# A change to a kernel

A Trainium2 kernel in raw Bass. Each change is traced through the code before it is run; then its result is given, and at the end why.

## The kernel

This version passes the check below. Lines that stand in the diff are not repeated here, as marked.

~~~python
from contextlib import ExitStack
import concourse.bass as bass
from concourse import mybir
ALU = mybir.AluOpType
ACT = mybir.ActivationFunctionType
# ... lines 6 to 16 stand in the diff
    K = D // P
    S = K * B
    HC = K // 2
    HS = S // 2
    TB = P // B
    NB = T // TB
# ... lines 23 to 33 stand in the diff
    with ExitStack() as ctx:
        def sb(name, shape, dt=F32):
            return ctx.enter_context(nc.sbuf_tensor(name, shape, dt))
        def psum(name):
            return ctx.enter_context(nc.psum_tensor(name, [P, 512], F32))
        ident = sb("ident", [P, P])
        w_in = sb("w_in", [P, GM, K, P])
        w_stage = sb("w_stage", [P, K, P])
        u_raw = sb("u_raw", [P, G, K, D])
        u_part = sb("u_part", [P, G, PARTS, K, D], F16)
        c_in = sb("c_in", [P, G, K, D])
        mlp_w = sb("mlp_w", [P, 2, K, D])
        mlp_wT = sb("mlp_wT", [P, 2, K, D])
        condT = sb("condT", [P, K, B])
        bias_in = sb("bias_in", [P, 5, K])
        mlp_pre = sb("mlp_pre", [P, 2, S])
        mlp_tanh = sb("mlp_tanh", [P, 2, S])
        mlp_sig = sb("mlp_sig", [P, 2, S])
        hidden = sb("hidden", [P, S])
        gate2 = sb("gate2", [P, S])
        v_raw = sb("v_raw", [P, G, S])
        v_bias = sb("v_bias", [P, GM, B])
        u_max = sb("u_max", [P, G])
        u_all = sb("u_all", [P, G])
        u_lim = sb("u_lim", [P, G])
        u_pow = sb("u_pow", [P, G])
# ... lines 60 to 66 stand in the diff
        xp = sb("xp", [P, GM, 2 * TB, 2, B])
# ... lines 68 to 114 stand in the diff
            xb = [x[bb].rearrange("(n t) d -> n t d", t=TB) for bb in range(B)]
            ob = [out[bb].rearrange("(n t) d -> n t d", t=TB) for bb in range(B)]
            def load_x(n):
                for bb in range(B):
                    sp.dma_start(x_tok[bb * TB:(bb + 1) * TB, :], xb[bb][n]).then_inc(s["x_in"], 16)
            def store_out(n):
                for bb in range(B):
                    sp.dma_start(ob[bb][n], o_tok[bb * TB:(bb + 1) * TB, :]).then_inc(s["out_st"], 16)
            for n, w in enumerate((W1, W2)):
                sp.dma_start(mlp_w[:, n], chunked(w)).then_inc(s["ld_mlp"], 16)
            for k in range(K):
                sp.dma_start(condT[:, k, :], cond[:, k * P:(k + 1) * P].rearrange("b p -> p b"),
                             allow_slow_non_contiguous=True).then_inc(s["ld_misc"], 16)
            for n, v in enumerate((b1, b2, b_r, b_z, b)):
                sp.dma_start(bias_in[:, n, :], v.rearrange("(c p) -> p c", p=P),
                             allow_slow_non_contiguous=True).then_inc(s["ld_misc"], 16)
            load_x(0)
            for n, w in enumerate(UG):
                sp.dma_start(u_raw[:, n], chunked(w)).then_inc(s["ld_u"], 16)
            for n, w in enumerate(WG):
                for m in range(K):
                    sp.dma_start(w_in[:, n * K + m], chunked(w)[:, :, m * P:(m + 1) * P]).then_inc(s["ld_w"], 16)
            for n, w in enumerate(CG):
                sp.dma_start(c_in[:, n], chunked(w)).then_inc(s["ld_c"], 16)
            sp.wait_ge(s["x_tr"], 1)
            load_x(1)
            sp.wait_ge(s["w_ok"], G)
            with sp.Fori(0, NB) as n:
                sp.wait_ge(s["x_tr"], sp.snap(n + 2))
                load_x(sp.snap((n + 2) % NB))
                with sp.Fori(0, GM) as i:
                    sp.wait_ge(s["proj_mm"], sp.snap(n * GM + i + 1))
                    sp.dma_start(w_stage[:, :, :], w_in[:, i]).then_inc(s["wst_in"], 16)
                sp.wait_ge(s["o_ev"], sp.snap(n + 1))
                store_out(sp.snap((n + (NB - 1)) % NB))
            sp.wait_ge(s["o_ev"], NB + 1)
            store_out(NB - 1)
            sp.wait_ge(s["x_in"], BYTES * (NB + 2))
            sp.wait_ge(s["out_st"], BYTES * (NB + 2))
        @block.gpsimd
        def _(pool):
            nc.gpsimd.memset(ident[:, :], 0.0).then_inc(s["ident_zero"], 1)
# ... lines 157 to 176 stand in the diff
        @block.tensor
        def _(pe):
            pe.wait_ge(s["ident_ok"], 1)
            for bank in ps_h:
                for q in range(4):
                    last = nc.tensor.matmul(bank[:, q * P:(q + 1) * P], ident[:, :], ident[:, :], start=(q == 0), stop=False,
                                            skip_group_check=True)
            last.then_inc(s["h_open"], 1)
            def transpose_block(bank, src):
                for c in range(K):
                    last = nc.tensor.transpose(bank[:, c * P:(c + 1) * P], src(c), ident[:, :])
                return last
            pe.wait_ge(s["ld_mlp"], 16 * 2)
            for n in range(2):
                for ki in range(K):
                    i = n * K + ki
                    if i >= 2:
                        pe.wait_ge(s["mlp_ev"], i - 1)
                    transpose_block((ps_x, ps_p)[i % 2],
                                    lambda c: mlp_w[:, n, c, ki * P:(ki + 1) * P]).then_inc(s["mlp_tr"], 1)
            pe.wait_ge(s["ld_misc"], 16 * (5 + K))
            pe.wait_ge(s["mlp_ev"], 2 * K)
            def small_product(bank, col, weight, rhs):
                for m in range(K):
                    for k in range(K):
# ... lines 202 to 210 stand in the diff
                return nc.tensor.matmul(bank[:, col:col + P], weight[:, k, :],
                                        y_next[:, k * B:(k + 1) * B, :].rearrange("p b t -> p (b t)"),
                                        start=(k == 0), stop=(k == K - 1))
# ... lines 214 to 233 stand in the diff
                end = (H_SLOT if g == H else SLOT) * m + WIDE
                to = bank[:, end - repeats * n * RUN:end].rearrange("p (r a c) -> p r a c", a=n, c=RUN)
                return nc.tensor.matmul(to[:, :, :, 0:run], u_part[:, g, part, k, gm * P:(gm + 1) * P],
                                        runs.unsqueeze(1).broadcast_to([P, repeats, n, run]),
                                        start=first and g != H, stop=False, skip_group_check=True)
# ... lines 239 to 245 stand in the diff
                    return last
                pe.wait_ge(s[src + "0"], t1)
                product(0, first, opens=True)
                product(1, first[:ahead], opens=True)
# ... lines 250 to 265 stand in the diff
                            pe.wait_ge(s["wst_in"], proj[0])
                            pe.wait_ge(s["y_ok"], proj[1])
                        if u < K:
                            last = projection(ps_p, 0, w_stage, u)
                        if u == K - 1:
                            last.then_inc(s["proj_mm"], 1)
                    if turn is not None and u == 0:
                        pe.wait_ge(s["x_in"], turn[0])
                        transpose_block(ps_x, lambda c: x_tok[:, c * P:(c + 1) * P]).then_inc(s["x_tr"], 1)
                    if turn is not None and u == 2:
# ... lines 276 to 282 stand in the diff
                steps(pe.snap(n * TB), TURN, turn=(pe.snap(n * BYTES + 2 * BYTES), nb))
                y_count = pe.snap(n * 2 + 4)
# ... lines 285 to 296 stand in the diff
            act.wait_ge(s["scale_ok"], 1)
            for g in range(G):
                A(u_part[:, g, 0], u_raw[:, g], ACT.Copy, scale=u_scale[:, g:g + 1]).then_inc(s["uhi"], 1)
            def seed(banks, g, at):
                if g == H:
# ... lines 302 to 324 stand in the diff
            def steps(t0, count, ring, turn=None, proj=None):
                for u in range(count):
                    t1 = act.snap(t0 + (u + 1))
                    if proj is not None and u == K:
                        act.wait_ge(s["proj_mm"], act.snap(proj[2] + 2))
                        store_projection(proj[0], proj[1], 0)
# ... lines 331 to 352 stand in the diff
                    if turn is not None and u in (1, 2):
                        act.wait_ge(s["o_sum"], act.snap(turn * 2 + (u - 2)))
                        A(y_cur[:, half[u - 1], :], y_next[:, half[u - 1], :], ACT.Copy).then_inc(s["y_copied"], 1)
                    if turn is not None and u == 3:
                        put_out(turn)
# ... lines 358 to 364 stand in the diff
                with act.Fori(0, GM) as i:
                    steps(act.snap(n * TB + i * BODY + TURN), BODY, act.snap((n % 2) * TB + i * BODY + TURN),
                          proj=(i, other, act.snap(n * GM + i)))
# ... lines 368 to 374 stand in the diff
            V = nc.vector
            for i in range(2 * K):
                dve.wait_ge(s["mlp_tr"], i + 1)
                V.tensor_copy(mlp_wT[:, i // K, i % K, :], (ps_x, ps_p)[i % 2][:, :]).then_inc(s["mlp_ev"], 1)
            dve.wait_ge(s["ld_misc"], 16 * (5 + K))
            def bcast(v):
                return v.unsqueeze(2).broadcast_to([P, K, B])
# ... lines 382 to 388 stand in the diff
                dve.wait_ge(s[nm + "_sig"], 1)
                if n == 0:
                    dve.wait_ge(s["mlp1_pre"], 1)
                    V.tensor_tensor(hidden[:, :], mlp_pre[:, 0, :], mlp_sig[:, 0, :], ALU.mult).then_inc(s["mlp1_h"], 1)
                else:
                    V.tensor_scalar(gate2[:, :], mlp_sig[:, 1, :], 2.0, None, ALU.add).then_inc(s["gate_ok"], 1)
            dve.wait_ge(s["ld_u"], 16 * G)
            for g in range(G):
                V.tensor_reduce(u_max[:, g:g + 1], u_raw[:, g].rearrange("p k n -> p (k n)"), AX_X, ALU.max,
                                apply_absolute_value=True).then_inc(s["umax_ok"], 1)
            mlp_layer(0)
            dve.wait_ge(s["uall_ok"], 1)
            V.tensor_scalar(u_lim[:, :], u_all[:, :], 1e-20, 1e20, ALU.max, ALU.min).then_inc(s["upow"], 1)
            dve.wait_ge(s["upow"], 1)
            V.tensor_scalar(u_pow[:, :].bitcast(I32), u_lim[:, :].bitcast(I32), EXP_MASK, None,
                            ALU.bitwise_and).then_inc(s["upow"], 1)
            dve.wait_ge(s["upow"], 2)
# ... lines 406 to 415 stand in the diff
            for g in range(G):
                wg = w_in[:, g * K:(g + 1) * K].rearrange("p m k n -> p (m k n)")
                V.tensor_scalar(wg, wg, pre_scale[:, g:g + 1], None, ALU.mult).then_inc(s["w_ok"], 1)
            mlp_layer(1)
            dve.wait_ge(s["gate_ok"], 1)
            def make_y(part, nb, n=None):
                dve.wait_ge(s["x_tr"], nb)
                if n is not None:
                    dve.wait_ge(s["y_copied"], dve.snap(n * 2 + (part + 1)))
                V.tensor_tensor(y_next[:, half[part], :], ps_x[:, :].rearrange("p (c t) -> p c t", t=TB)[:, half[part], :],
                                gate2[:, half[part]].unsqueeze(2).broadcast_to([P, HS, TB]), ALU.mult).then_inc(s["y_ok"], 1)
            for part in range(2):
                make_y(part, 1)
            for g in range(G):
                dve.wait_ge(s["uhi"], g + 1)
                flat = lambda a: a.rearrange("p k n -> p (k n)")
                V.scalar_tensor_tensor(flat(u_part[:, g, 1]), flat(u_raw[:, g]), u_scale[:, g:g + 1],
# ... lines 433 to 446 stand in the diff
                    V.tensor_tensor(xp[:, g * K:(g + 1) * K, 0:TB, 0, bb], src[:, :, :, bb],
                                    v_bias[:, g * K:(g + 1) * K, bb:bb + 1].broadcast_to([P, K, TB]),
# ... lines 449 to 504 stand in the diff
            def steps(t0, count, turn=None):
                for u in range(count):
                    state(dve.snap(t0 + (u + 1)))
                    gates(dve.snap(t0 + (u + 2)))
                    if turn is not None and u < 2:
                        make_out(u, turn[0])
                    if turn is not None and u >= 2:
                        make_y(u - 2, turn[2], turn[1])
            gates(1)
            with dve.Fori(0, NB) as n:
                other = dve.snap(((n + 1) % 2) * TB)
                steps(dve.snap(n * TB), TURN, turn=(other, n, dve.snap(n + 2)))
                with dve.Fori(0, GM) as i:
                    steps(dve.snap(n * TB + i * BODY + TURN), BODY)
            dve.wait_ge(s["copied"], 1)
            for part in range(2):
                make_out(part, (NB - 1) % 2 * TB)
_INS = ["x", "cond_1024", "L0_cond_W1", "L0_cond_b1", "L0_cond_W2", "L0_cond_b2",
        "L1_cond_W_z", "L1_cond_U_z", "L1_cond_C_z", "L1_cond_b_z",
        "L1_cond_W_r", "L1_cond_U_r", "L1_cond_C_r", "L1_cond_b_r",
        "L1_cond_W", "L1_cond_U", "L1_cond_C", "L1_cond_b"]
def kernel(**inputs):
    import numpy as _np
    import concourse.bacc as _bacc
    from concourse import mybir as _mybir
    from concourse.bass_utils import run_bass_kernel_spmd as _run
    nc = _bacc.Bacc("TRN2", target_bir_lowering=False, num_devices=1)
    arrays, args = {}, []
    for name in _INS:
        a = _np.ascontiguousarray(inputs[name])
        arrays[f"in_{name}"] = a
        args.append(nc.dram_tensor(f"in_{name}", a.shape, _mybir.dt.from_np(a.dtype), kind="ExternalInput").ap())
    shape = inputs["x"].shape
    args.append(nc.dram_tensor("out_dram", shape, _mybir.dt.float32, kind="ExternalOutput").ap())
    gru_kernel(nc, *args)
    r = _run(nc, [arrays], core_ids=[0])
    return r.results[0]["out_dram"]
~~~

## The check

Each version is built for the chip and then run in the instruction-level simulator with its race detector on. The run must end, and the outputs must be finite and agree with the reference within bounds. A version can fail by a data race, a semaphore race, a deadlock, NaN or inf, wrong values, a read of memory that it has not written, or a refusal by the build. The simulator fills memory that was never written with NaN and refuses most reads of bytes that still belong to an earlier tile.

## Change 1, to the kernel above

~~~diff
--- before.py
+++ after.py
@@ -6,11 +6,13 @@
 F32 = mybir.dt.float32
 F16 = mybir.dt.float16
 I32 = mybir.dt.int32
-AX_X = mybir.AxisListType.X
+AX_X, AX_XY = mybir.AxisListType.X, mybir.AxisListType.XY
 RMAX = bass.bass_isa.ReduceOp.max
 P = 128
 R, Z, H = 0, 1, 2
-H_SCALE = 2.0 ** 13
+PART_SCALE = 2.0 ** 13
+H_SCALE = 4.0
+TINY, HUGE = 1e-20, 1e20
 EXP_MASK = 0x7F800000
 def gru_kernel(nc, x, cond, W1, b1, W2, b2, W_z, U_z, C_z, b_z, W_r, U_r, C_r, b_r, W, U, C, b, out):
     B, T, D = x.shape
@@ -23,11 +25,12 @@
     G = 3
     GM = G * K
     PARTS = 2
-    ADDENDS = (2 * PARTS + 1, 2 * PARTS + 1, PARTS)
-    STEP, RUN, WIDE = 3, 12, 48
+    STREAMS = (PARTS, PARTS, 1)
+    STEP, HIGH, LOW, RUN, WIDE = 7, 2, 6, 24, 48
+    AGAIN = LOW - HIGH
     SLOT = WIDE + RUN
     PITCH = HS * STEP + RUN - B * STEP
-    KEEP, NEW = 0, PARTS
+    KEEP, NEW = 0, 1
     BODY = TB // GM
     TURN = TB - GM * BODY
     assert BODY > K and TURN >= 3
@@ -60,7 +63,7 @@
         u_inv = sb("u_inv", [P, G])
         u_scale = sb("u_scale", [P, G])
         pre_scale = sb("pre_scale", [P, G])
-        tanh_scale = sb("tanh_scale", [P, G])
+        act_scale = sb("act_scale", [P, G])
         x_tok = sb("x_tok", [P, D])
         y_next = sb("y_next", [P, S, TB])
         y_cur = sb("y_cur", [P, S, TB])
@@ -68,47 +71,45 @@
         hist = sb("hist", [P, S, 2 * TB])
         oT = sb("oT", [P, S, TB])
         o_tok = sb("o_tok", [P, D])
-        r_scan = sb("r_scan", [P, S, STEP])
-        n_scan = sb("n_scan", [P, S, STEP])
-        h_cur, z_mul = r_scan[:, :, STEP - 1], n_scan[:, :, STEP - 1]
-        z_keep = r_scan[:, :, 1]
-        h_part = sb("h_part", [P, 2 * 2 * PARTS * PITCH + RUN], F16)
-        rh_part = sb("rh_part", [P, 2 * PARTS * PITCH + RUN], F16)
+        h_fac, z_fac = (sb(f"{n}_fac", [P, S, STEP]) for n in "hz")
+        r_term, k_term, n_term = (sb(f"{n}_term", [P, S, STEP]) for n in "rkn")
+        UP_H, UP_N = PART_SCALE / H_SCALE, PART_SCALE / 2
+        ROUND_H, ROUND_N = (1.5 * 2.0 ** 23 * bound / 2 ** 11 for bound in (H_SCALE, 2.0))
+        h_cur, z_two, z_keep, cand = h_fac[:, :, 1], z_fac[:, :, 1], k_term[:, :, 0], n_term[:, :, 0]
+        h_part = sb("h_part", [P, 2 * PARTS * PITCH + RUN], F16)
+        rh_part = sb("rh_part", [P, 2 * PITCH + RUN], F16)
         th_z = sb("th_z", [P, S])
         keep = sb("keep", [P, S])
         zn = sb("zn", [P, S])
-        ps_z, ps_x, ps_o, ps_p = (psum(f"ps_{n}") for n in ("z", "x", "o", "p"))
-        pair_r, pair_h = (ctx.enter_context(nc.psum_tensor(f"pair_{n}", [P, 2, 512], F32)) for n in "rh")
-        ps_r, ps_h = ([pair[:, hf, :] for hf in range(2)] for pair in (pair_r, pair_h))
+        h_inv = sb("h_inv", [P, S])
+        ps_x, ps_p = (psum(f"ps_{n}") for n in "xp")
+        pair_r, pair_z, pair_h = (ctx.enter_context(nc.psum_tensor(f"pair_{n}", [P, 2, 512], F32)) for n in "rzh")
+        ps_r, ps_z, ps_h = ([pair[:, hf, :] for hf in range(2)] for pair in (pair_r, pair_z, pair_h))
         SUM = 256
         H_SLOT, H_SUM = 256, 128
-        def cols(bank, g, m0, m1):
-            runs = bank[:, SLOT * m0:SLOT * m1].rearrange("p (m a c) -> p m a c", c=RUN, m=m1 - m0)
-            return runs[:, :, SLOT // RUN - ADDENDS[g]:, STEP - 1:STEP * B:STEP]
+        def addends(banks):
+            runs = banks[:, 0:SLOT * HC].rearrange("p (m a c) -> p m a c", c=RUN, m=HC)[:, :, :, 0:B * STEP]
+            return runs.rearrange("p m a (b c) -> p m b a c", c=STEP)[:, :, :, :, HIGH:LOW + 1:AGAIN]
         def candidate_cols(banks):
-            runs = banks.rearrange("p (m c) -> p m c", c=H_SLOT)[:, :, WIDE - PARTS * RUN:WIDE]
-            return runs.rearrange("p m (a c) -> p m a c", c=RUN)[:, :, :, STEP - 1:STEP * B:STEP]
+            runs = banks.rearrange("p (m c) -> p m c", c=H_SLOT)[:, :, WIDE - RUN:WIDE - RUN + B * STEP]
+            return runs.rearrange("p m (b c) -> p m c b", c=STEP)[:, :, HIGH:LOW + 1:AGAIN]
         names = ("ld_misc ld_mlp ld_u ld_c ld_w ident_zero ident_ok "
                  "mlp_tr mlp_ev mlp1_mm mlp1_pre mlp1_th mlp1_sig mlp1_h mlp2_mm mlp2_pre mlp2_th mlp2_sig gate_ok "
                  "v_mm v_raw_ok v_ok umax_ok uall_ok upow scale_ok uhi u_ok w_ok "
                  "x_in x_tr y_ok y_copied proj0_mm proj0_ok wst_in proj_mm xp_ok o_sum o_tr o_ev out_st "
-                 "seed0 h_open h0_ready r0_mm r1_mm z_mm z_keep h_ok h0_mm h1_mm r0_sum r1_sum z_sum h0_sum h1_sum r0_th r1_th z_th h0_th h1_th "
-                 "rhi0 rhi1 rh0 rh1 khi keep_ok nhi0 nhi1 hs0 hs1 copied scan_zero rh_zero")
+                 "seed0 h_open h0_ready r0_mm r1_mm z0_mm z1_mm keep0 keep1 h_ok h0_mm h1_mm r0_sum r1_sum z0_sum z1_sum h0_sum h1_sum r0_in r1_in z0_th z1_th n0_in n1_in "
+                 "rh0 rh1 z0_two z1_two keep_ok inv_ok hs0 hs1 copied cleared")
         s = {n: ctx.enter_context(nc.semaphore("s_" + n)) for n in names.split()}
         block = ctx.enter_context(nc.Block())
         chunked = lambda w: w.rearrange("(c p) n -> p c n", p=P)
         kb = lambda a: a.rearrange("p (k b) -> p k b", b=B)
         UG, WG, CG = (U_r, U_z, U), (W_r, W_z, W), (C_r, C_z, C)
         half = (slice(0, HS), slice(HS, S))
-        by_half = lambda a: a.rearrange("p (h s) -> p h s", h=2)
-        def part_of(parts, count, hf, part):
+        def part_of(parts, count, hf, part=0):
             at = (hf * count + part) * PITCH
             return parts[:, at:at + HS * STEP]
-        def place(parts, count, hf, part, step=STEP - 1):
-            return part_of(parts, count, hf, part).rearrange("p (s c) -> p s c", c=STEP)[:, :, step]
-        def keep_place():
-            both = h_part[:, 0:2 * 2 * PARTS * PITCH].rearrange("p (h a s c) -> p h a s c", h=2, a=2 * PARTS, c=STEP)
-            return both[:, :, KEEP, 0:HS, STEP - 1]
+        both = lambda t: t[:, :, 0:AGAIN + 1:AGAIN]
+        twice = lambda a: a.unsqueeze(2).broadcast_to([P, a.shape[1], 2])
         BYTES = 16 * B
         @block.sync
         def _(sp):
@@ -157,20 +158,20 @@
             pool.wait_ge(s["ident_zero"], 1)
             nc.gpsimd.affine_select(out=ident[:, :], in_=ident[:, :], compare_op=ALU.not_equal, fill=1.0,
                                     base=0, pattern=[[-1, P]], channel_multiplier=1).then_inc(s["ident_ok"], 1)
-            nc.gpsimd.memset(r_scan[:, :, :], 0.0)
-            nc.gpsimd.memset(n_scan[:, :, :], 0.0)
-            nc.gpsimd.memset(rh_part[:, :], 0.0).then_inc(s["rh_zero"], 1)
-            nc.gpsimd.memset(h_part[:, :], 0.0).then_inc(s["scan_zero"], 1)
-            pool.wait_ge(s["rh_zero"], 1)
-            for hf in range(2):
-                for step in range(STEP - 1):
-                    nc.gpsimd.memset(place(rh_part, PARTS, hf, 0, step), -1.0)
+            for t in (h_fac, z_fac, r_term, k_term, n_term):
+                nc.gpsimd.memset(t[:, :, :], 0.0).then_inc(s["cleared"], 1)
+            nc.gpsimd.memset(h_part[:, :], 0.0)
+            nc.gpsimd.memset(rh_part[:, :], 0.0)
             nc.gpsimd.memset(hist[:, :, TB:2 * TB], 0.0)
             nc.gpsimd.memset(y_cur[:, :, :], 0.0)
-            pool.wait_ge(s["scan_zero"], 1)
-            for hf in range(2):
-                nc.gpsimd.memset(place(h_part, 2 * PARTS, hf, KEEP, 0), -1.0)
-                nc.gpsimd.memset(place(h_part, 2 * PARTS, hf, NEW, 0), -1.0).then_inc(s[f"hs{hf}"], 1)
+            pool.wait_ge(s["cleared"], 5)
+            for t, up in ((h_fac, UP_H), (z_fac, UP_N)):
+                nc.gpsimd.memset(t[:, :, HIGH:LOW + 1:AGAIN], up)
+                nc.gpsimd.memset(t[:, :, HIGH + 1], -1.0 / up)
+            for t, rounding, up in ((r_term, ROUND_H, UP_H), (k_term, ROUND_H, UP_H), (n_term, ROUND_N, UP_N)):
+                nc.gpsimd.memset(t[:, :, 1], rounding)
+                last = nc.gpsimd.memset(t[:, :, HIGH], -rounding * up)
+            last.then_inc(s["r0_in"], 1)
             nc.gpsimd.memset(xp[:, :, :, :, :], 0.0).then_inc(s["h0_ready"], 1)
             pool.wait_ge(s["umax_ok"], G)
             nc.gpsimd.partition_all_reduce(u_all[:, :], u_max[:, :], P, RMAX).then_inc(s["uall_ok"], 1)
@@ -202,9 +203,9 @@
                         last = nc.tensor.matmul(bank[:, col + m * B:col + (m + 1) * B], weight[:, k, m * P:(m + 1) * P],
                                                 rhs[:, k, :], start=(k == 0), stop=(k == K - 1))
                 return last
-            small_product(ps_o, 0, mlp_wT[:, 0], condT).then_inc(s["mlp1_mm"], 1)
+            small_product(ps_z[1], 0, mlp_wT[:, 0], condT).then_inc(s["mlp1_mm"], 1)
             pe.wait_ge(s["mlp1_h"], 1)
-            small_product(ps_o, 0, mlp_wT[:, 1], kb(hidden[:, :])).then_inc(s["mlp2_mm"], 1)
+            small_product(ps_z[1], 0, mlp_wT[:, 1], kb(hidden[:, :])).then_inc(s["mlp2_mm"], 1)
             pe.wait_ge(s["x_in"], BYTES)
             transpose_block(ps_x, lambda c: x_tok[:, c * P:(c + 1) * P]).then_inc(s["x_tr"], 1)
             def projection(bank, col, weight, k):
@@ -214,20 +215,20 @@
             pe.wait_ge(s["w_ok"], G)
             pe.wait_ge(s["y_ok"], 2)
             pe.wait_ge(s["gate_ok"], 1)
-            for g, bank in enumerate((ps_x, ps_o, ps_p)):
+            for g, bank in enumerate((ps_x, ps_z[1], ps_p)):
                 for m in range(K):
                     for k in range(K):
                         last = projection(bank, m * P, w_in[:, g * K + m], k)
                 last.then_inc(s["proj0_mm"], 1)
             pe.wait_ge(s["ld_c"], 16 * G)
             for g in range(G):
-                last = small_product(ps_z, g * S, c_in[:, g], condT)
+                last = small_product(ps_z[0], g * S, c_in[:, g], condT)
             last.then_inc(s["v_mm"], 1)
             pe.wait_ge(s["u_ok"], G)
             pe.wait_ge(s["seed0"], G)
             pe.wait_ge(s["h0_ready"], 1)
             def tile(bank, m, g, gm, k, part, parts, first=False, closing=False):
-                n = ADDENDS[g] if g == H else ADDENDS[g] - 1
+                n = STREAMS[g]
                 at = k // HC * n * PITCH + k % HC * B * STEP
                 repeats, run = (1, B * STEP) if closing else (WIDE // (n * RUN), RUN)
                 runs = parts[:, at:at + n * PITCH].rearrange("p (a c) -> p a c", c=PITCH)[:, :, 0:run]
@@ -239,7 +240,7 @@
             def staggered(banks, g, parts, src, name, t1):
                 first, second = ([(m, k, part) for m in range(HC) for k in range(kh * HC, (kh + 1) * HC) for part in range(PARTS)]
                                  for kh in range(2))
-                ahead = 5 if g == R else 3
+                ahead = 7 if g == R else 2
                 def product(mh, tiles, opens=False, closes=False):
                     for n, (m, k, part) in enumerate(tiles):
                         last = tile(banks[mh], m, g, mh * HC + m, k, part, parts, opens and n == 0, closes and n == len(tiles) - 1)
@@ -250,16 +251,17 @@
                 pe.wait_ge(s[src + "1"], t1)
                 product(0, second, closes=True).then_inc(s[name + "0_mm"], 1)
                 product(1, first[ahead:] + second, closes=True).then_inc(s[name + "1_mm"], 1)
-            def update_gate():
-                tiles = [(m, k, part) for m in range(K) for k in range(K) for part in range(PARTS)]
+            def update_gate(hf):
+                tiles = [(m, k, part) for m in range(HC) for k in range(K) for part in range(PARTS)]
                 for n, (m, k, part) in enumerate(tiles):
-                    last = tile(ps_z, m, Z, m, k, part, h_part, n == 0, n == len(tiles) - 1)
-                last.then_inc(s["z_mm"], 1)
+                    last = tile(ps_z[hf], m, Z, hf * HC + m, k, part, h_part, n == 0, n == len(tiles) - 1)
+                last.then_inc(s[f"z{hf}_mm"], 1)
             def steps(t0, count, proj=None, turn=None):
                 for u in range(count):
                     t1 = pe.snap(t0 + (u + 1))
                     staggered(ps_r, R, h_part, "hs", "r", t1)
-                    update_gate()
+                    for hf in range(2):
+                        update_gate(hf)
                     staggered(ps_h, H, rh_part, "rh", "h", t1)
                     if proj is not None:
                         if u == 0:
@@ -276,7 +278,7 @@
                         put_out(turn[1])
             def put_out(nb):
                 pe.wait_ge(s["o_sum"], nb * 2 if isinstance(nb, int) else pe.snap(nb * 2))
-                transpose_block(ps_o, lambda c: oT[:, c * B:(c + 1) * B, :].rearrange("p b t -> p (b t)"))\
+                transpose_block(ps_p, lambda c: oT[:, c * B:(c + 1) * B, :].rearrange("p b t -> p (b t)"))\
                     .then_inc(s["o_tr"], 1)
             with nc.Fori(0, NB, engines=[mybir.EngineType.PE], hint_back_edge=True) as n:
                 nb = pe.snap(n + 1)
@@ -285,12 +287,13 @@
                 with pe.Fori(0, GM) as i:
                     steps(pe.snap(n * TB + i * BODY + TURN), BODY, proj=(pe.snap((n * GM + i + 1) * 16), y_count))
             staggered(ps_r, R, h_part, "hs", "r", T + 1)
-            update_gate()
+            update_gate(0)
             put_out(NB + 1)
         @block.scalar
         def _(act):
             A = nc.scalar.activation
             act.sem_inc(s["out_st"], BYTES)
+            nc.scalar.preload_act_table_set("sigmoid_and_others")
             for n, nm in enumerate(("mlp1", "mlp2")):
                 act.wait_ge(s[nm + "_pre"], 1)
                 A(mlp_tanh[:, n, :], mlp_pre[:, n, :], ACT.Tanh, scale=0.5).then_inc(s[nm + "_th"], 1)
@@ -302,23 +305,32 @@
                     return A(candidate_cols(banks.rearrange("p h c -> p (h c)")),
                              xp[:, g * K:(g + 1) * K, at].rearrange("p m a b -> p m a b"), ACT.Copy)
                 src = xp[:, g * K:(g + 1) * K, at, 0]
-                if g == Z:
-                    return A(cols(banks, Z, 0, K)[:, :, ADDENDS[Z] - 1, :], src, ACT.Copy)
                 to = banks[:, :, 0:SLOT * HC].rearrange("p h (m c) -> p h m c", c=SLOT)
-                return A(to[:, :, :, WIDE + STEP - 1:WIDE + STEP * B:STEP],
+                return A(to[:, :, :, WIDE + HIGH:WIDE + STEP * B:STEP],
                          src.rearrange("p (h m) b -> p h m b", h=2), ACT.Copy)
             act.wait_ge(s["h0_ready"], 1)
             act.wait_ge(s["proj0_ok"], 2 * G)
             act.wait_ge(s["h_open"], 1)
-            for g, banks in ((R, pair_r), (Z, ps_z), (H, pair_h)):
+            for g, banks in ((R, pair_r), (Z, pair_z), (H, pair_h)):
                 seed(banks, g, 0).then_inc(s["seed0"], 1)
-            scale_reg = [act.alloc_register(f"tanh_scale_{g}") for g in range(G)]
-            for g in range(G):
-                act.reg_load(scale_reg[g], tanh_scale[0:1, g:g + 1].bitcast(I32))
-            def tanh(to, bank, g, n, wait, t1, done):
-                act.wait_ge(s[wait], t1)
+            scale_reg = [act.alloc_register(f"act_scale_{g}") for g in range(G)]
+            for g in range(G):
+                act.reg_load(scale_reg[g], act_scale[0:1, g:g + 1].bitcast(I32))
+            def total_of(bank, g):
                 at = H_SUM if g == H else SUM
-                A(to, bank[:, at:at + n], ACT.Tanh, scale=scale_reg[g]).then_inc(s[done], 1)
+                return bank[:, at:at + HS]
+            def reset_gate(hf, t1):
+                act.wait_ge(s[f"r{hf}_sum"], t1)
+                A(both(r_term[:, half[hf]]), twice(total_of(ps_r[hf], R)), ACT.Sigmoid, scale=scale_reg[R]).then_inc(s[f"r{hf}_in"], 1)
+            def update_gate(hf, t1):
+                act.wait_ge(s[f"z{hf}_sum"], t1)
+                A(th_z[:, half[hf]], total_of(ps_z[hf], Z), ACT.Tanh, scale=scale_reg[Z]).then_inc(s[f"z{hf}_th"], 1)
+            def kept_share(hf, t1):
+                act.wait_ge(s[f"z{hf}_th"], t1)
+                A(both(k_term[:, half[hf]]), twice(th_z[:, half[hf]]), ACT.Copy, scale=-0.5, bias=0.5).then_inc(s[f"keep{hf}"], 1)
+            def candidate(hf, t1):
+                act.wait_ge(s[f"h{hf}_sum"], t1)
+                A(both(n_term[:, half[hf]]), twice(total_of(ps_h[hf], H)), ACT.Tanh, scale=scale_reg[H]).then_inc(s[f"n{hf}_in"], 1)
             def store_projection(i, ring, bb):
                 return A(xp[:, i, bass.ds(ring, TB), 0, bb], ps_p[:, bb * TB:(bb + 1) * TB], ACT.Identity,
                          bias=v_bias[:, i, bb:bb + 1])
@@ -331,22 +343,18 @@
                     prv = act.snap(ring + (u - 1) if u else (ring + (2 * TB - 1)) % (2 * TB))
                     nxt = act.snap(ring + (u + 1) if u < count - 1 else (ring + count) % (2 * TB))
                     for hf in range(2):
-                        tanh(r_scan[:, half[hf], 1], ps_r[hf], R, HS, f"r{hf}_sum", t1, f"r{hf}_th")
+                        reset_gate(hf, t1)
                     A(hist[:, :, bass.ds(prv, 1)], h_cur.unsqueeze(2), ACT.Copy)
                     if proj is not None and u == K:
                         store_projection(proj[0], proj[1], 1).then_inc(s["xp_ok"], 1)
-                    tanh(th_z[:, :], ps_z, Z, S, "z_sum", t1, "z_th")
-                    storing = proj is not None and u % BODY == K
-                    if not storing:
-                        seed(pair_r, R, nxt)
-                    act.wait_ge(s["z_th"], t1)
-                    A(z_keep, th_z[:, :], ACT.Copy, scale=-0.5, bias=0.5).then_inc(s["z_keep"], 1)
-                    A(z_mul, th_z[:, :], ACT.Copy, scale=H_SCALE / 2, bias=H_SCALE / 2)
-                    if storing:
-                        seed(pair_r, R, nxt)
-                    tanh(n_scan[:, half[0], 1], ps_h[0], H, HS, "h0_sum", t1, "h0_th")
-                    seed(ps_z, Z, nxt)
-                    tanh(n_scan[:, half[1], 1], ps_h[1], H, HS, "h1_sum", t1, "h1_th")
+                    update_gate(0, t1)
+                    seed(pair_r, R, nxt)
+                    kept_share(0, t1)
+                    update_gate(1, t1)
+                    kept_share(1, t1)
+                    candidate(0, t1)
+                    seed(pair_z, Z, nxt)
+                    candidate(1, t1)
                     if proj is not None and u == K:
                         act.wait_ge(s["xp_ok"], act.snap(proj[2] + 1))
                     seed(pair_h, H, nxt)
@@ -358,7 +366,7 @@
             def put_out(nb):
                 act.wait_ge(s["o_tr"], nb)
                 act.wait_ge(s["out_st"], nb * BYTES if isinstance(nb, int) else act.snap(nb * BYTES))
-                A(o_tok[:, :], ps_o[:, :], ACT.Copy).then_inc(s["o_ev"], 1)
+                A(o_tok[:, :], ps_p[:, :], ACT.Copy).then_inc(s["o_ev"], 1)
             with act.Fori(0, NB) as n:
                 other = act.snap(((n + 1) % 2) * TB)
                 steps(act.snap(n * TB), TURN, act.snap((n % 2) * TB), act.snap(n + 1))
@@ -368,7 +376,7 @@
             act.wait_ge(s["h_ok"], T)
             A(hist[:, :, (T - 1) % (2 * TB)], h_cur, ACT.Copy).then_inc(s["copied"], 1)
             for hf in range(2):
-                tanh(r_scan[:, half[hf], 1], ps_r[hf], R, HS, f"r{hf}_sum", T + 1, f"r{hf}_th")
+                reset_gate(hf, T + 1)
             put_out(NB + 1)
         @block.vector
         def _(dve):
@@ -382,7 +390,7 @@
             def mlp_layer(n):
                 nm = ("mlp1", "mlp2")[n]
                 dve.wait_ge(s[nm + "_mm"], 1)
-                V.tensor_tensor(kb(mlp_pre[:, n, :]), kb(ps_o[:, 0:S]), bcast(bias_in[:, n, :]),
+                V.tensor_tensor(kb(mlp_pre[:, n, :]), kb(ps_z[1][:, 0:S]), bcast(bias_in[:, n, :]),
                                 ALU.add).then_inc(s[nm + "_pre"], 1)
                 dve.wait_ge(s[nm + "_th"], 1)
                 V.tensor_scalar(mlp_sig[:, n, :], mlp_tanh[:, n, :], 0.5, 0.5, ALU.mult, ALU.add).then_inc(s[nm + "_sig"], 1)
@@ -406,10 +414,10 @@
             V.tensor_scalar(u_inv[:, :].bitcast(I32), u_pow[:, :].bitcast(I32), EXP_MASK, None,
                             ALU.bitwise_xor).then_inc(s["upow"], 1)
             for g in range(G):
-                V.tensor_scalar(tanh_scale[:, g:g + 1], u_pow[:, g:g + 1], 2.0 ** -28, None, ALU.mult)
+                V.tensor_scalar(act_scale[:, g:g + 1], u_pow[:, g:g + 1], 2.0 ** (-28 if g == Z else -27), None, ALU.mult)
             dve.wait_ge(s["upow"], 3)
             for g in range(G):
-                V.tensor_scalar(pre_scale[:, g:g + 1], u_inv[:, g:g + 1], 2.0 ** (27 if g == H else 26), None, ALU.mult)
+                V.tensor_scalar(pre_scale[:, g:g + 1], u_inv[:, g:g + 1], 2.0 ** 26, None, ALU.mult)
             V.tensor_scalar(u_scale[:, :], u_inv[:, :], 2.0 ** 13, None, ALU.mult).then_inc(s["scale_ok"], 1)
             dve.wait_ge(s["ld_w"], 16 * GM)
             dve.wait_ge(s["scale_ok"], 1)
@@ -433,14 +441,16 @@
                                        flat(u_part[:, g, 0]), ALU.mult, ALU.subtract).then_inc(s["u_ok"], 1)
             dve.wait_ge(s["v_mm"], 1)
             for g in range(G):
-                last = V.tensor_tensor(kb(v_raw[:, g, :]), kb(ps_z[:, g * S:(g + 1) * S]), bcast(bias_in[:, 2 + g, :]), ALU.add)
+                last = V.tensor_tensor(kb(v_raw[:, g, :]), kb(ps_z[0][:, g * S:(g + 1) * S]), bcast(bias_in[:, 2 + g, :]), ALU.add)
             last.then_inc(s["v_raw_ok"], 1)
             dve.wait_ge(s["v_raw_ok"], 1)
             for g in range(G):
                 last = V.tensor_scalar(v_bias[:, g * K:(g + 1) * K, :], kb(v_raw[:, g, :]), pre_scale[:, g:g + 1], None, ALU.mult)
             last.then_inc(s["v_ok"], 1)
+            for banks in (pair_r, pair_z):
+                V.memset(banks[:, :, 0:SLOT * HC].rearrange("p h (m c) -> p h m c", c=SLOT)[:, :, :, WIDE:SLOT], 0.0)
             dve.wait_ge(s["v_ok"], 1)
-            for g, bank in enumerate((ps_x, ps_o, ps_p)):
+            for g, bank in enumerate((ps_x, ps_z[1], ps_p)):
                 dve.wait_ge(s["proj0_mm"], g + 1)
                 src = bank[:, :].rearrange("p (m b t) -> p m t b", b=B, t=TB)
                 for bb in range(B):
@@ -449,56 +459,63 @@
                                     ALU.add).then_inc(s["proj0_ok"], 1)
             dve.wait_ge(s["h0_ready"], 1)
             dve.sem_inc(s["proj_mm"], 1)
-            def total(bank, g, m, done):
-                return V.tensor_reduce(bank[:, SUM:SUM + m * B].rearrange("p (m b) -> p m b", b=B),
-                                       cols(bank, g, 0, m).rearrange("p m a b -> p m b a"), AX_X, ALU.add).then_inc(s[done], 1)
+            def total(banks, hf, name):
+                V.tensor_reduce(banks[hf][:, SUM:SUM + HS].rearrange("p (m b) -> p m b", b=B),
+                                addends(banks[hf]), AX_XY, ALU.add).then_inc(s[f"{name}{hf}_sum"], 1)
             def candidate_total(hf):
                 V.tensor_reduce(ps_h[hf][:, H_SUM:H_SUM + HS].rearrange("p (m b) -> p m b", b=B),
                                 candidate_cols(ps_h[hf]).rearrange("p m a b -> p m b a"), AX_X, ALU.add).then_inc(s[f"h{hf}_sum"], 1)
-            def low(parts, count, hi, hf, factors):
-                return V.tensor_tensor_scan(part_of(parts, count, hf, hi + 1), factors[:, half[hf]].rearrange("p s c -> p (s c)"),
-                                     part_of(parts, count, hf, hi), 0.0, ALU.mult, ALU.subtract)
+            def both_parts(to, hf, factors, terms):
+                return V.tensor_tensor_scan(to, factors[:, half[hf]].rearrange("p s c -> p (s c)"),
+                                            terms[:, half[hf]].rearrange("p s c -> p (s c)"), 0.0, ALU.mult, ALU.add)
             def gates(t1):
-                def gated_high(hf):
-                    dve.wait_ge(s[f"r{hf}_th"], t1)
-                    V.scalar_tensor_tensor(place(rh_part, PARTS, hf, 0), r_scan[:, half[hf], 1], 1.0,
-                                           h_cur[:, half[hf]], ALU.add, ALU.mult).then_inc(s[f"rhi{hf}"], 1)
-                def gated_low(hf):
-                    dve.wait_ge(s[f"rhi{hf}"], t1)
-                    low(rh_part, PARTS, 0, hf, r_scan).then_inc(s[f"rh{hf}"], 1)
                 for hf in range(2):
                     dve.wait_ge(s[f"r{hf}_mm"], t1)
-                    total(ps_r[hf], R, HC, f"r{hf}_sum")
-                for hf in range(2):
-                    gated_high(hf)
-                    gated_low(hf)
-                dve.wait_ge(s["z_mm"], t1)
-                total(ps_z, Z, K, "z_sum")
+                    total(ps_r, hf, "r")
+                def gated(hf):
+                    dve.wait_ge(s[f"r{hf}_in"], t1 if hf else (t1 * 2 if isinstance(t1, int) else dve.snap(t1 * 2)))
+                    both_parts(part_of(rh_part, 1, hf), hf, h_fac, r_term).then_inc(s[f"rh{hf}"], 1)
+                gated(0)
+                dve.wait_ge(s["z0_mm"], t1)
+                total(ps_z, 0, "z")
+                gated(1)
             def state(t1):
+                def z_twice(hf):
+                    dve.wait_ge(s[f"z{hf}_th"], t1)
+                    V.tensor_scalar(z_fac[:, half[hf], 1:AGAIN + 2:AGAIN], twice(th_z[:, half[hf]]), 1.0, TINY,
+                                    ALU.add, ALU.add).then_inc(s[f"z{hf}_two"], 1)
+                def z_inverse(hf):
+                    dve.wait_ge(s[f"z{hf}_two"], t1)
+                    V.reciprocal(z_fac[:, half[hf], AGAIN], z_two[:, half[hf]]).then_inc(s[f"n{hf}_in"], 1)
+                def kept(hf):
+                    dve.wait_ge(s[f"keep{hf}"], t1)
+                    both_parts(part_of(h_part, PARTS, hf, KEEP), hf, h_fac, k_term)
+                def new(hf):
+                    dve.wait_ge(s[f"n{hf}_in"], t2)
+                    both_parts(part_of(h_part, PARTS, hf, NEW), hf, z_fac, n_term).then_inc(s[f"hs{hf}"], 1)
+                t2 = dve.snap(t1 * 2)
+                dve.wait_ge(s["z1_mm"], t1)
+                total(ps_z, 1, "z")
+                z_twice(0)
                 dve.wait_ge(s["h0_mm"], t1)
                 candidate_total(0)
-                dve.wait_ge(s["z_keep"], t1)
-                V.tensor_tensor(keep_place(), by_half(z_keep), by_half(h_cur), ALU.mult).then_inc(s["khi"], 1)
-                def keep_low(hf):
-                    dve.wait_ge(s["khi"], t1)
-                    low(h_part, 2 * PARTS, KEEP, hf, r_scan)
-                def new_high(hf):
-                    dve.wait_ge(s[f"h{hf}_th"], t1)
-                    V.tensor_tensor(place(h_part, 2 * PARTS, hf, NEW), z_mul[:, half[hf]],
-                                    n_scan[:, half[hf], 1], ALU.mult).then_inc(s[f"nhi{hf}"], 1)
-                def new_low(hf):
-                    dve.wait_ge(s[f"nhi{hf}"], t1)
-                    low(h_part, 2 * PARTS, NEW, hf, n_scan).then_inc(s[f"hs{hf}"], 1)
+                z_twice(1)
+                z_inverse(0)
+                kept(0)
                 dve.wait_ge(s["h1_mm"], t1)
                 candidate_total(1)
-                for hf in range(2):
-                    new_high(hf)
-                    keep_low(hf)
-                    new_low(hf)
-                V.tensor_tensor(zn[:, :], z_mul, n_scan[:, :, 1], ALU.mult)
-                V.tensor_tensor(keep[:, :], z_keep, h_cur, ALU.mult).then_inc(s["keep_ok"], 1)
+                new(0)
+                z_inverse(1)
+                kept(1)
+                new(1)
+                V.tensor_tensor(keep[:, :], z_keep, h_cur, ALU.mult)
+                V.scalar_tensor_tensor(zn[:, :], z_two, H_SCALE / 2, cand, ALU.mult, ALU.mult).then_inc(s["keep_ok"], 1)
                 dve.wait_ge(s["keep_ok"], t1)
-                V.tensor_tensor(h_cur, keep[:, :], zn[:, :], ALU.add).then_inc(s["h_ok"], 1)
+                V.tensor_tensor(h_fac[:, :, 1:AGAIN + 2:AGAIN], twice(keep[:, :]), twice(zn[:, :]), ALU.add).then_inc(s["h_ok"], 1)
+                dve.wait_ge(s["h_ok"], t1)
+                V.reciprocal(h_inv[:, :], h_cur).then_inc(s["inv_ok"], 1)
+                dve.wait_ge(s["inv_ok"], t1)
+                V.tensor_scalar(h_fac[:, :, AGAIN], h_inv[:, :], HUGE, -HUGE, ALU.min, ALU.max).then_inc(s["r0_in"], 1)
             def make_out(part, ring):
                 V.scalar_tensor_tensor(oT[:, half[part], :], hist[:, half[part], bass.ds(ring, TB)], 1.0 / H_SCALE,
                                        y_cur[:, half[part], :], ALU.mult, ALU.add).then_inc(s["o_sum"], 1)
~~~

### Trace

**1. Inventory.**
- Constants: STEP 3→7, HIGH 2, LOW 6, AGAIN 4, RUN 24, NEW 1, STREAMS (2,2,1).
- - Buffers: `h_fac`, `z_fac`, `r_term`, `k_term`, `n_term`, `h_inv` replace the two scan tensors; `h_part` and `rh_part` change size. `tanh_scale` becomes `act_scale`.
- PSUM: `ps_z` and `ps_o` become `pair_z`; `ps_o` uses move to `ps_z[1]` or `ps_p`.
- Semaphores: `cleared`, `z0_mm/z1_mm`, `keep0/1`, `r0_in/r1_in`, `n0_in/n1_in`, `z*_two`, `inv_ok` are added; `rhi*`, `khi`, `nhi*`, `scan_zero`, `rh_zero` go.
- Pool: new constant memsets; the old `place(...)` memsets and their increments are removed.
- PE: `update_gate(hf)`, `ahead` 7 or 2, `n = STREAMS[g]`, `put_out` into `ps_p`.
- ACT: `reset_gate`, `kept_share`, `candidate`, new seed columns, table preload.
- DVE: `both_parts` scans, reciprocals, a PSUM memset, reordered `gates` and `state`.

**2. PSUM space.** `ps_x` and `ps_p` are two banks and three pairs are six, which makes 8 banks. Each partition has 8 banks of 2 KiB, so this fits. The SBUF growth is small, mainly several `[P, S, 7]` tensors.

**3. Scan arithmetic.** Does one scan of seven steps give both halves? Factors of `h_fac` are 0, h, up, -1/up, 1/h, h, up; terms are r, round, -round·up, 0, r, 0, 0. Step 0 gives r; step 1 gives r·h+round; step 2 gives up·(rounded r·h), the high part at index HIGH=2; step 3 gives minus the rounded value; step 4 gives r−rounded/h; step 5 gives the residual; step 6 gives the low part at LOW=6. The indices agree: `both` covers 0 and 4, while `1:AGAIN + 2:AGAIN` covers 1 and 5. The first step has h=0 and a cleared inverse, and it stays finite.

**4. Slot shapes.** Taking B=2 and D=512 as an example (the input shape is not printed): K=4, S=8, HS=4, HC=2, TB=64, BODY=5, TURN=4. A run uses B·STEP=14 of 24 columns. With n=2, `repeats` is 48/48=1; for H, n=1 and `repeats` is 2, and the closing tile writes columns 24 to 37, the same that `candidate_cols` reads. Seeds for R and Z go to 50 and 57, inside the third run that `addends` includes. These agree.

**5. Shared counter `r0_in`.** Can the wait for 2·t1 be met by the wrong increments? Pool gives 1, ACT gives one per `reset_gate(0)`, DVE one at the end of each `state`. Before `gated(0)` at t1 the most there can be is 1 + t1 + (t1−1) = 2·t1, because ACT's next increment needs `r0_sum` t1+1, which DVE issues later. All of them are required. `n{hf}_in` is likewise t1 from DVE plus t1 from ACT. No premature pass.

**6. Removed pool block and the waits that go with it.** The removed line is
`nc.gpsimd.memset(place(h_part, 2 * PARTS, hf, NEW, 0), -1.0).then_inc(s[f"hs{hf}"], 1)`.
It gave `hs0` and `hs1` their first count. The waits are in `staggered`: `pe.wait_ge(s[src + "0"], t1)` and `pe.wait_ge(s[src + "1"], t1)`, called with src `"hs"` and `t1 = pe.snap(t0 + (u + 1))`. On the first trip n=0, u=0, t1=1, so PE needs `hs0` ≥ 1.

Who adds to `hs0` now? The new pool block increments `ident_zero`, `ident_ok`, `cleared` five times, `r0_in`, `h0_ready` and `uall_ok`. `h_part` is cleared by `nc.gpsimd.memset(h_part[:, :], 0.0)` with no increment. ACT does `act.sem_inc(s["out_st"], BYTES)`; DVE does `dve.sem_inc(s["proj_mm"], 1)`. SP's increments are DMA names. The only remaining increment is `.then_inc(s[f"hs{hf}"], 1)` in `new(hf)`, inside `state`.

**7. Following the cycle.** DVE issues `gates(1)` first, which begins with `dve.wait_ge(s["r0_mm"], 1)`. `r0_mm` rises only from `product(0, second, closes=True).then_inc(s[name + "0_mm"], 1)`, after PE's `hs0` and `hs1` waits. `new(0)` for t1=1 comes in `state(1)`, after `gates(1)` in DVE's queue. So PE waits at `hs0`=0 for DVE, and DVE waits at `r0_mm`=0 for PE. ACT stands at `r0_sum` ≥ 1, whose producer is the same blocked DVE stream. SP then waits for `x_tr` or `proj_mm` that PE never reaches. A later trip would have the same deficit: at t1=2 PE wants 2 while `state(1)` could have supplied only 1, and the tail asks T+1 against at most T. The deficit is not an artefact of the first trip.

Is some missing line able to supply it? Every omitted range is marked as standing in the diff, and the pool range 157 to 176 is covered whole. None now holds an `hs` increment but the one in `new(hf)`.

**8. Does the prologue reach that point?** PE waits `ident_ok`, `ld_mlp`, `mlp_ev`, `mlp1_h`, `w_ok`, `y_ok`, `gate_ok`, `ld_c`, `u_ok`, `seed0`, `h0_ready`. ACT seeds after `proj0_ok` 6, given by DVE at two per gate for B=2. Pool's `cleared` wait of 5 has five memsets. The chain completes, so the stop is at the first recurrent product.

**9. PSUM memset before the projection is evacuated.** DVE zeroes columns 48:72 and 120:144 of both `pair_z` banks after `v_mm`. PE issued the projection into `ps_z[1]` before `v_mm`, so there is no overlap in time. But DVE reads that projection only afterwards, in `enumerate((ps_x, ps_z[1], ps_p))`. Those columns of the Z projection are therefore lost, giving wrong values for the first block. `ps_r` and `ps_z[0]` carry nothing needed by then. This would be a value fault only if the run ended.

**10. Other operands.** Scans read SBUF and write F16 SBUF; reductions have one PSUM input; Pool touches no PSUM. Putting `put_out` on `ps_p` lets it follow the projection stores: at u=2 of a turn, ACT's stores of the previous projection come before `o_sum` is reached through DVE's gates. No earlier failure appears here.

**11. Weighing.** The missing first count of `hs0`/`hs1` blocks PE and DVE on each other on every schedule, before any output is compared. The lost Z projection columns are a second fault that this stop hides. The forecast is a deadlock at the first recurrent step.

Verdict before the run: it deadlocks (chance of passing: 3 in 100).

### Result

The version failed with a data race.

~~~text
RaceCondition: Single-core race (core 0)
READ(pair_z) without proper synchronization with prior op WRITE(pair_z) which is DVE instruction #43, but this READ is only synchronized with DVE instructions through #41.
Prior Instruction I-2011 : DVE Memset out=[dt.float32@pair_z_set+48:[[1024, 128], [512, 2], [72, 2], [1, 24]]] mode=Const constant=0 
Current Instruction I-2017 : DVE TensorTensor wait:S[s_proj0_mm]>=2 out=[dt.float32@xp_set+2048:[[6144, 128], [512, 4], [4, 64]]] in=[dt.float32@pair_z_set+512:[[1024, 128], [128, 4], [1, 64]], dt.float32@v_bias_set+8:[[24, 128], [2, 4], [0, 64]]] op=AluOpType.add  update:S[s_proj0_ok]++1
~~~

## Trying a fix

Step 9 found it: DVE #43, I-2011, clears `pair_z` from 48; I-2017 reads `ps_z[1]` from 512, synchronized only through #41. The memset must follow evacuation and precede ACT's seeds. Step 6's missing `hs0` and `hs1` counts are restored too.

~~~diff
--- before.py
+++ after.py
@@ -161,6 +161,6 @@
             for t in (h_fac, z_fac, r_term, k_term, n_term):
                 nc.gpsimd.memset(t[:, :, :], 0.0).then_inc(s["cleared"], 1)
-            nc.gpsimd.memset(h_part[:, :], 0.0)
-            nc.gpsimd.memset(rh_part[:, :], 0.0)
+            nc.gpsimd.memset(h_part[:, :], 0.0).then_inc(s["hs0"], 1)
+            nc.gpsimd.memset(rh_part[:, :], 0.0).then_inc(s["hs1"], 1)
             nc.gpsimd.memset(hist[:, :, TB:2 * TB], 0.0)
             nc.gpsimd.memset(y_cur[:, :, :], 0.0)
@@ -310,5 +310,5 @@
                          src.rearrange("p (h m) b -> p h m b", h=2), ACT.Copy)
             act.wait_ge(s["h0_ready"], 1)
-            act.wait_ge(s["proj0_ok"], 2 * G)
+            act.wait_ge(s["proj0_ok"], 2 * G + 2)
             act.wait_ge(s["h_open"], 1)
             for g, banks in ((R, pair_r), (Z, pair_z), (H, pair_h)):
@@ -448,6 +448,4 @@
                 last = V.tensor_scalar(v_bias[:, g * K:(g + 1) * K, :], kb(v_raw[:, g, :]), pre_scale[:, g:g + 1], None, ALU.mult)
             last.then_inc(s["v_ok"], 1)
-            for banks in (pair_r, pair_z):
-                V.memset(banks[:, :, 0:SLOT * HC].rearrange("p h (m c) -> p h m c", c=SLOT)[:, :, :, WIDE:SLOT], 0.0)
             dve.wait_ge(s["v_ok"], 1)
             for g, bank in enumerate((ps_x, ps_z[1], ps_p)):
@@ -458,4 +456,8 @@
                                     v_bias[:, g * K:(g + 1) * K, bb:bb + 1].broadcast_to([P, K, TB]),
                                     ALU.add).then_inc(s["proj0_ok"], 1)
+            dve.wait_ge(s["proj0_ok"], 2 * G)
+            for banks in (pair_r, pair_z):
+                V.memset(banks[:, :, 0:SLOT * HC].rearrange("p h (m c) -> p h m c", c=SLOT)[:, :, :, WIDE:SLOT],
+                         0.0).then_inc(s["proj0_ok"], 1)
             dve.wait_ge(s["h0_ready"], 1)
             dve.sem_inc(s["proj_mm"], 1)
~~~

The six evacuations finish before either memset, and ACT seeds only after `proj0_ok` reaches 8, so neither the projection nor a seed is erased. Pool supplies the first `hs0` and `hs1` counts, making T+1 with the loop's T. The counts carry little risk. What remains is what the race hid: the recurrent schedule's other orderings, the seven-step scan's rounding and the reciprocal of a zero state. Tracing these shows no further stop. Chance of passing: 77 in 100.

The patched version passed the check.

The run confirms that the prologue race is gone and that the recurrence now runs to its end with outputs within bounds; the patched version was not run on a chip. This cures the fault: the clears come after all six projection reads, and ACT seeds after them. It gives up nothing but the early place of the clears: they already stood behind DVE's wait on `v_mm`, which PE gives after all its projections, and they now also wait for the evacuations. The clears and the `hs0`/`hs1` counts ran together, so neither hunk is proven alone.

## Why change 1 failed

The deciding rule, which the Trainium skill's VectorE page supports for consecutive operations: issue order on DVE does not by itself make a read after a write safe; it takes a wait or an explicit drain. An increment given before a clear cannot cover it. A semaphore alone would have quieted the race detector on this pair and left zeros in the projection.

Before the change nothing cleared these columns, and the Z projection lay in `ps_o`, apart from the gate sums in `ps_z`.

The second fault has its own rule: a count that the first trip waits for must come from an increment that does not itself depend on that wait; here the loop's own increments all do. Pool's memsets of the `NEW` places gave it before.

A chip would be harmed: the queue is strict FIFO, so the clear precedes the read and data is lost, although by the code this version would also stop at the missing counts before that loss reached an output. Staleness itself is less sure there, since the two `ps_x` adds intervene, and that page says one intervening DVE operation removed it.

The trace in hindsight. Step 9 found the pair but said it "would be a value fault only if the run ended". It took DVE issue order to settle the access, and did not ask which increment covers the memsets.

Step 11 then ranked the missing `hs0`/`hs1` count first, "before any output is compared". The detector objects at the read, in the prologue, which by step 8 runs before PE's first recurrent product. Step 8 listed waits, passed over this read, and so wrongly placed the stop "at the first recurrent product". Step 11 is also wrong that the deadlock hides the fault of step 9: the detector reported that pair first.

Steps 6 and 7 recount correctly: `new(hf)` is the only source of `hs0`/`hs1`, behind `gates(1)`. That deadlock is a real second fault by the code. No run showed it, because the race came first and the patched version mends both at once: Pool's clears of `h_part` and `rh_part` now increment `hs0` and `hs1`.

To carry over. When a change adds a clear of a PSUM bank that earlier held a prologue result, check that the result's readers come before the clear, and that an increment issued by the clear itself, or by a later compute instruction or drain on its engine, is waited on before the next access (for an access by the same engine an explicit drain in between serves too). Rank an unordered access in the prologue above a deadlock that begins later.
